# A change to a kernel

A Trainium2 kernel in Tile for eight cores. Each change is traced through the code before it is run; then its result is given, and at the end why.

## The inputs

From the reference program:

~~~python
kernel_name = 'mk_prb_d1_jaxref_r4_a5697a'
_drawn_inputs = setup_float32
def setup_float32(seed: int=0):
    np.random.seed(seed)
    _w = jnp.asarray
    def _L0_attn_setup():
        import jax, jax.numpy as jnp
        import numpy as np
        DIM = 256
        B, N = (8, 1024)
        EPS = 1e-06
        key = jax.random.key(0)
        k1, k2, k3, k4 = jax.random.split(key, 4)
        x = jax.random.normal(k1, (B, N, DIM), dtype=jnp.float32)
        s = 1.0 / np.sqrt(DIM)
        W_qkv = jax.random.uniform(k2, (3 * DIM, DIM), jnp.float32, -s, s)
        W_out = jax.random.uniform(k3, (DIM, DIM), jnp.float32, -s, s)
        b_out = jax.random.uniform(k4, (DIM,), jnp.float32, -s, s)
        return {'x': x, 'W_qkv': W_qkv, 'W_out': W_out, 'b_out': b_out}
    _L0_attn_in = _L0_attn_setup()
    def _L0_ffn_setup():
        import jax, jax.numpy as jnp
        import numpy as np
        B, T, C = (2, 128, 256)
        I = 1024
        E = 8
        K = 2
        key = jax.random.key(0)
        ks = jax.random.split(key, 8)
        s = 0.02
        return {'x': jax.random.normal(ks[0], (B, T, C), jnp.float32), 'Wr1': jax.random.normal(ks[1], (C, C // 4), jnp.float32) * s, 'br1': jnp.zeros((C // 4,), jnp.float32), 'Wr2': jax.random.normal(ks[2], (C // 4, E), jnp.float32) * s, 'br2': jnp.zeros((E,), jnp.float32), 'Ws1': jax.random.normal(ks[3], (C, I), jnp.float32) * s, 'bs1': jnp.zeros((I,), jnp.float32), 'Ws2': jax.random.normal(ks[4], (I, C), jnp.float32) * s, 'bs2': jnp.zeros((C,), jnp.float32), 'We1': jax.random.normal(ks[5], (E, C, I), jnp.float32) * s, 'be1': jnp.zeros((E, I), jnp.float32), 'We2': jax.random.normal(ks[6], (E, I, C), jnp.float32) * s, 'be2': jnp.zeros((E, C), jnp.float32)}
    _L0_ffn_in = _L0_ffn_setup()
    _d = {'L0_attn_x': _L0_attn_in['x'], 'L0_attn_W_qkv': _L0_attn_in['W_qkv'], 'L0_attn_W_out': _L0_attn_in['W_out'], 'L0_attn_b_out': _L0_attn_in['b_out'], 'L0_ffn_Wr1': _L0_ffn_in['Wr1'], 'L0_ffn_br1': _L0_ffn_in['br1'], 'L0_ffn_Wr2': _L0_ffn_in['Wr2'], 'L0_ffn_br2': _L0_ffn_in['br2'], 'L0_ffn_Ws1': _L0_ffn_in['Ws1'], 'L0_ffn_bs1': _L0_ffn_in['bs1'], 'L0_ffn_Ws2': _L0_ffn_in['Ws2'], 'L0_ffn_bs2': _L0_ffn_in['bs2'], 'L0_ffn_We1': _L0_ffn_in['We1'], 'L0_ffn_be1': _L0_ffn_in['be1'], 'L0_ffn_We2': _L0_ffn_in['We2'], 'L0_ffn_be2': _L0_ffn_in['be2']}
    _x0 = _d['L0_attn_x']
    _d['L0_attn_x'] = jax.random.normal(jax.random.fold_in(jax.random.key(0), 1), (8, 512, 256), dtype=_x0.dtype)
    del _x0
    return _d
def setup_float32(seed=0):
    import zlib
    import numpy as np
    out = dict(_drawn_inputs(seed))
    spreads = {'L0_ffn_br1': (0.0, 0.1),
     'L0_ffn_br2': (0.0, 0.1),
     'L0_ffn_bs1': (0.0, 0.1),
     'L0_ffn_bs2': (0.0, 0.1),
     'L0_ffn_be1': (0.0, 0.35),
     'L0_ffn_be2': (0.0, 0.1)}
    factors = {'L0_attn_W_qkv': 3.697, 'L0_attn_W_out': 3.624}
    for name, (base, spread) in spreads.items():
        noise = np.random.default_rng([zlib.crc32(name.encode()), seed]).standard_normal(out[name].shape)
        drawn = base * np.exp(spread * noise) if base else spread * noise
        out[name] = jnp.asarray(drawn.astype(out[name].dtype))
    for name, factor in factors.items():
        out[name] = (out[name] * factor).astype(out[name].dtype)
    return out
def setup_inputs():
    return {k: jnp.asarray(v).astype(jnp.bfloat16) for k, v in setup_float32(0).items()}
~~~

## The kernel

This version passes the check below.

~~~python
import concourse.bass as bass
from concourse import mybir
from concourse.libnrt import CoreAddress, get_dma_mask_from_physical, logical_to_physical_core_id
from concourse.masks import make_identity, make_upper_triangular
BF = mybir.dt.bfloat16
F32 = mybir.dt.float32
I32 = mybir.dt.int32
ALU = mybir.AluOpType
ACTF = mybir.ActivationFunctionType
AX = mybir.AxisListType
ET = mybir.EngineType
GROUPS = [list(range(8))]
E = 8
C2, POOL0, TS, NT = 118, 128, 32, 8
PLACES = (1, 2, 2, 1, 1, 1)
STARTS = [TS * sum(PLACES[:i]) for i in range(len(PLACES))]
SLOTS = POOL0 + TS * NT
MID = SLOTS // 2
FAR = 9000.0
def input_shard_spec():
    return {"L0_attn_x": (("core_a", "core_b", "hbm"), None, None)}
def kernel(tc, ins, outs):
    nc = tc.nc
    x = ins["L0_attn_x"]
    out = outs[0]
    mm = nc.tensor.matmul
    tr = nc.tensor.transpose
    V = nc.vector
    with (
        tc.manual_schedule(engines={ET.PE, ET.Activation, ET.DVE, ET.Pool}),
        tc.sbuf_pool(name="const", bufs=1) as cp,
        tc.sbuf_pool(name="work", bufs=4) as wp,
        tc.psum_pool(name="ph", bufs=3) as ph,
        tc.psum_pool(name="pa", bufs=1) as pa,
        tc.psum_pool(name="py", bufs=2) as py,
    ):
        xs = cp.tile([128, 4, 256], BF, name="xs")
        xv = x[0].rearrange("(t p) c -> p t c", p=128)
        nc.sync.dma_start(xs[:, 0, :], xv[:, 0, :])
        nc.scalar.dma_start(xs[:, 1, :], xv[:, 1, :])
        nc.sync.dma_start(xs[:, 2:4, :], xv[:, 2:4, :])
        wr1 = cp.tile([128, 2, 64], BF, name="wr1")
        nc.sync.dma_start(wr1[:], ins["L0_ffn_Wr1"].rearrange("(k p) j -> p k j", p=128))
        ws1 = cp.tile([128, 2, 1024], BF, name="ws1")
        nc.sync.dma_start(ws1[:], ins["L0_ffn_Ws1"].rearrange("(k p) i -> p k i", p=128))
        br1 = cp.tile([64, 1], BF, name="br1")
        nc.sync.dma_start(br1[:], ins["L0_ffn_br1"][:].unsqueeze(1))
        wr2 = cp.tile([65, 8], BF, name="wr2")
        nc.sync.dma_start(wr2[0:64, :], ins["L0_ffn_Wr2"][:, :])
        nc.sync.dma_start(wr2[64:65, :], ins["L0_ffn_br2"][:].unsqueeze(0))
        bs1 = cp.tile([128, 8], BF, name="bs1")
        nc.sync.dma_start(bs1[:], ins["L0_ffn_bs1"].rearrange("(p b) -> p b", b=8))
        wv = cp.tile([128, 2, 256], BF, name="wv")
        nc.sync.dma_start(wv[:], ins["L0_attn_W_qkv"][512:768, :].rearrange("(t p) c -> p t c", p=128))
        woT = cp.tile([128, 2, 256], BF, name="woT")
        nc.sync.dma_start_transpose(woT[:], ins["L0_attn_W_out"][:, :])
        ws2 = cp.tile([128, 8, 256], BF, name="ws2")
        nc.sync.dma_start(ws2[:], ins["L0_ffn_Ws2"].rearrange("(p b) c -> p b c", b=8))
        wqT = cp.tile([128, 2, 512], BF, name="wqT")
        nc.sync.dma_start_transpose(wqT[:], ins["L0_attn_W_qkv"][0:512, :])
        be1 = cp.tile([128, 8, 8], BF, name="be1")
        nc.sync.dma_start(be1[:], ins["L0_ffn_be1"].rearrange("e (p b) -> p e b", b=8))
        nc.scalar.preload_act_table(ACTF.Sqrt)
        warm = cp.tile([128, 512], BF, name="warm")
        V.memset(warm[:], 0.0)
        ident = cp.tile([128, 128], BF, name="ident")
        make_identity(nc, ident[:])
        utri = cp.tile([128, 128], BF, name="utri")
        make_upper_triangular(nc, utri[:], val=1.0, diag=False)
        iota8 = cp.tile([128, 8], F32, name="iota8")
        nc.gpsimd.iota(iota8[:], pattern=[[1, 8]], base=0, channel_multiplier=0, allow_small_or_imprecise_dtypes=True)
        riota = cp.tile([128, 8], F32, name="riota")
        nc.gpsimd.iota(riota[:], pattern=[[-1, 8]], base=7, channel_multiplier=0, allow_small_or_imprecise_dtypes=True)
        iota = cp.tile([128, SLOTS], BF, name="iota")
        nc.gpsimd.iota(iota[:], pattern=[[1, SLOTS]], base=1 - MID, channel_multiplier=0, allow_small_or_imprecise_dtypes=True)
        eps = cp.tile([128, 1], F32, name="eps")
        V.memset(eps[:], 1e-5)
        onesq = cp.tile([128, 128], BF, name="onesq")
        V.memset(onesq[:], 1.0)
        r1T = cp.tile([65, 512], BF, name="r1T")
        dsel = cp.tile([128, 4, SLOTS], BF, name="dsel")
        dgat = cp.tile([128, 4, SLOTS], BF, name="dgat")
        h2 = cp.tile([128, 8, 128], BF, name="h2")
        bsel = cp.tile([10, 128], BF, name="bsel")
        subv = cp.tile([128, 8], F32, name="subv")
        flov = cp.tile([128, 8], F32, name="flov")
        basev = cp.tile([128, 8], F32, name="basev")
        posv = cp.tile([128, 8], F32, name="posv")
        starts = cp.tile([128, 6], F32, name="starts")
        sizes = cp.tile([128, 6], F32, name="sizes")
        for c, (tile_, vals) in enumerate((
            (subv, [1e6, 1e6, float(C2), 0, 0, 0, 0, 0]),
            (flov, [0, 0, 0.5, 0, 0, 0, 0, 0]),
            (basev, [FAR + 1000.0, FAR + 1000.0, 0] + [float(C2)] * 5),
            (posv, [0] * 8),
            (starts, [float(v) for v in STARTS]),
            (sizes, [float(TS * v) for v in PLACES]),
        )):
            nc.gpsimd.memset(tile_[:], vals[-1])
            for i, v in enumerate(vals):
                if v != vals[-1]:
                    nc.gpsimd.memset(tile_[:, i : i + 1], v)
        b2 = cp.tile([10, 256], BF, name="b2")
        wvo = cp.tile([128, 2, 256], BF, name="wvo")
        xT = cp.tile([128, 2, 512], BF, name="xT")
        wup = py.tile([128, 2, 512], F32, name="wup", tag="y")
        for i in range(8):
            mm(wup[:, i % 2, :], warm[:, 0:128], warm[:], start=True, stop=True)
        xn = cp.tile([128, 4, 256], BF, name="xn")
        st = cp.tile([128, 4, 6], F32, name="st")
        mv = cp.tile([128, 4, 2], F32, name="mv")
        rstd = cp.tile([128, 4], F32, name="rstd")
        def stats(t):
            V.bn_stats(st[:, t, :], xs[:, t, :])
        def aggr(h):
            for t in (2 * h, 2 * h + 1):
                V.bn_aggr(mv[:, t, :], st[:, t, :])
            hv = slice(2 * h, 2 * h + 2)
            nc.scalar.activation(rstd[:, hv], mv[:, hv, 1], ACTF.Sqrt, bias=eps[:])
        def norm(h):
            hv = slice(2 * h, 2 * h + 2)
            V.reciprocal(rstd[:, hv], rstd[:, hv])
            for t in (2 * h, 2 * h + 1):
                V.tensor_scalar(xn[:, t, :], xs[:, t, :], mv[:, t, 0:1], rstd[:, t : t + 1], ALU.subtract, ALU.mult)
        def x_T(j, a, b):
            for t in range(a, b):
                for k in range(2):
                    tr(xtp[j][:, k, (t - a) * 128 : (t - a + 1) * 128], xn[:, t, k * 128 : (k + 1) * 128], ident[:])
        xtp = [ph.tile([128, 2, 128], BF, name=f"xtp{j}", tag="h") for j in range(2)]
        xtp.append(py.tile([128, 2, 256], BF, name="xtp2", tag="y"))
        stats(0)
        stats(1)
        aggr(0)
        stats(2)
        norm(0)
        x_T(0, 0, 1)
        nc.scalar.copy(xT[:, :, 0:128], xtp[0][:])
        x_T(1, 1, 2)
        stats(3)
        aggr(1)
        nc.scalar.preload_act_table(ACTF.Silu)
        V.tensor_copy(xT[:, :, 128:256], xtp[1][:])
        norm(1)
        nc.gpsimd.memset(r1T[64:65, :], 1.0)
        perm = cp.tile([1, 9], I32, name="perm")
        nc.gpsimd.memset(perm[:], 0)
        nc.gpsimd.dma_start(b2[0:8, :], ins["L0_ffn_be2"][:, :])
        nc.gpsimd.dma_start(b2[8:9, :], ins["L0_ffn_bs2"][:].unsqueeze(0))
        nc.gpsimd.dma_start(b2[9:10, :], ins["L0_attn_b_out"][:].unsqueeze(0))
        class Dense:
            def __init__(self, wa, wb, bias, last=True, rank=None):
                self.bias, self.last, self.hts, self.hps, self.yp = bias, last, {}, {}, None
                if rank is None:
                    self.w1 = lambda k, i: wa[:, k, i::8]
                    self.w2 = lambda i: wb[:, i, :]
                else:
                    self.w1 = lambda k, i: wa[:, bass.ds(rank, 1), k, i::8].squeeze(1)
                    self.w2 = lambda i: wb[:, bass.ds(rank, 1), i, :].squeeze(1)
            def fc1(self, i):
                hp = ph.tile([128, 512], F32, name="hp", tag="h")
                for k in range(2):
                    mm(hp[:], self.w1(k, i), xT[:, k, :], start=k == 0, stop=k == 1)
                self.act(i, hp[:])
            def fc1_part(self, i, a, b, hp=None):
                if a == 0:
                    self.hps[i] = ph.tile([128, 512], F32, name="hp", tag="h")[:] if hp is None else hp
                for k in range(2):
                    mm(self.hps[i][:, a:b], self.w1(k, i), xT[:, k, a:b], start=(a == 0 and k == 0), stop=k == 1, skip_group_check=True)
            def act(self, i, hp):
                h = wp.tile([128, 512], BF, name="h")
                nc.scalar.activation(h[:], hp, ACTF.Silu, bias=self.bias(i))
                self.hts[i] = h
            def fc2(self, i):
                if self.yp is None:
                    self.yp = py.tile([128, 4, 256], F32, name="yp", tag="y")
                for t in range(4):
                    mm(self.yp[:, t, :], self.hts[i][:, t * 128 : (t + 1) * 128], self.w2(i),
                       start=(i == 0 and t % 2 == 0), stop=(i == 7 and self.last), skip_group_check=True)
            def steps(self):
                out = []
                for i in range(10):
                    if i < 8:
                        out.append(lambda i=i: self.fc1(i))
                    if i >= 2:
                        out.append(lambda i=i: self.fc2(i - 2))
                return out
        acc = cp.tile([128, 4, 256], F32, name="acc")
        ob = cp.tile([128, 4, 256], BF, name="ob")
        sh = Dense(ws1, ws2, lambda i: bs1[:, i : i + 1])
        S = [lambda f=f, i=i: f(i) for f, i in (
            (sh.fc1, 4), (sh.fc1, 5), (sh.fc2, 0), (sh.fc2, 1), (sh.fc1, 6), (sh.fc2, 2), (sh.fc1, 7), (sh.fc2, 3),
            (sh.fc2, 4), (sh.fc2, 5), (sh.fc2, 6), (sh.fc2, 7))]
        pr = ph.tile([64, 512], F32, name="pr", tag="h")
        def router(a, b):
            for k in range(2):
                mm(pr[:, a:b], wr1[:, k, :], xT[:, k, a:b], start=(a == 0 and k == 0), stop=k == 1, skip_group_check=True)
        early = py.tile([128, 2, 512], F32, name="early", tag="y")
        def parts(blocks, a, b):
            for i in blocks:
                sh.fc1_part(i, a, b, early[:, i % 2, :] if i > 1 else None)
        router(0, 128)
        parts(range(4), 0, 128)
        router(128, 256)
        parts(range(2), 128, 256)
        x_T(2, 2, 4)
        parts(range(2, 4), 128, 256)
        V.tensor_copy(xT[:, :, 256:512], xtp[2][:])
        pw = pa.tile([128, 2, 256], F32, name="pw", tag="pl")
        for m in range(2):
            for k in range(2):
                mm(pw[:, m, :], wv[:, k, m * 128 : (m + 1) * 128], woT[:, k, :], start=k == 0, stop=k == 1)
        router(256, 512)
        V.memset(bsel[:], 0.0)
        V.tensor_copy(bsel[:, C2:POOL0], ident[0:10, 0:10])
        V.memset(h2[:, :, C2:POOL0], 0.0)
        V.tensor_scalar(r1T[0:64, :], pr[:], br1[:], 0.0, ALU.add, ALU.max)
        V.tensor_copy(wvo[:], pw[:])
        parts(range(4), 256, 512)
        for i in range(4):
            sh.act(i, sh.hps[i])
        pl = ph.tile([128, 4, 8], F32, name="pl", tag="h")
        for t in range(4):
            mm(pl[:, t, :], r1T[:, t * 128 : (t + 1) * 128], wr2[:], start=True, stop=True)
        lg = cp.tile([128, 4, 8], F32, name="lg")
        V.tensor_copy(lg[:], pl[:])
        mx = cp.tile([128, 4, 8], F32, name="mx")
        mi = cp.tile([128, 4, 8], mybir.dt.uint32, name="mi")
        for t in range(4):
            V.max(mx[:, t, :], lg[:, t, :])
        for t in range(4):
            V.max_index(mi[:, t, :], mx[:, t, :], lg[:, t, :])
        sm = cp.tile([128, 4, 8], F32, name="sm")
        V.tensor_tensor(sm[:], mx[:], mx[:, :, 0:1].to_broadcast([128, 4, 8]), ALU.subtract)
        mif = cp.tile([128, 4, 2], F32, name="mif")
        V.tensor_copy(mif[:], mi[:, :, 0:2])
        th = cp.tile([128, 4, 8], F32, name="th")
        nc.scalar.activation(th[:], sm[:], ACTF.Tanh, scale=0.5)
        sel = cp.tile([128, 2, 4, 8], F32, name="sel")
        iota8b = iota8[:].unsqueeze(1).to_broadcast([128, 4, 8])
        for j in range(2):
            V.tensor_tensor(sel[:, j], iota8b, mif[:, :, j : j + 1].to_broadcast([128, 4, 8]), ALU.is_equal)
        mb = cp.tile([128, 4, 8], BF, name="mb")
        V.tensor_tensor(mb[:], sel[:, 0], sel[:, 1], ALU.add)
        dn = cp.tile([128, 4, 8], F32, name="dn")
        V.tensor_scalar(dn[:], th[:], -1.0, 1.0, ALU.mult, ALU.add)
        V.reciprocal(dn[:], dn[:])
        for j in range(4):
            S[j]()
        pp = pa.tile([128, 5, 8], F32, name="pp", tag="pl")
        mm(pp[:, 0:4, :], utri[:], mb[:], start=True, stop=False, skip_group_check=True)
        for t in range(4):
            mm(pp[:, t + 1 : 5, :], onesq[:], mb[:, t : t + 1, :].to_broadcast([128, 4 - t, 8]), start=False, stop=t == 3, skip_group_check=True)
        S[4]()
        S[5]()
        S[6]()
        cnt = cp.tile([128, 5, 8], F32, name="cnt")
        V.tensor_copy(cnt[:], pp[:])
        ex = cp.tile([128, 4, 8], F32, name="ex")
        V.scalar_tensor_tensor(ex[:], th[:], 1.0, dn[:], ALU.add, ALU.mult)
        key = cp.tile([128, 8], F32, name="key")
        V.scalar_tensor_tensor(key[:], cnt[:, 4, :], 8.0, riota[:], ALU.mult, ALU.add)
        sme = cp.tile([128, 4], F32, name="sme")
        V.tensor_reduce(sme[:], ex[:], AX.X, ALU.add)
        cmp_ = cp.tile([128, 8, 8], F32, name="cmp_")
        V.tensor_tensor(cmp_[:], key[:].unsqueeze(1).to_broadcast([128, 8, 8]), key[:].unsqueeze(2).to_broadcast([128, 8, 8]), ALU.is_gt)
        V.reciprocal(sme[:], sme[:])
        rank = cp.tile([128, 8], F32, name="rank")
        V.tensor_reduce(rank[:], cmp_[:], AX.X, ALU.add)
        gd = cp.tile([128, 4], F32, name="gd")
        V.tensor_tensor(gd[:], ex[:, :, 0], ex[:, :, 1], ALU.subtract)
        R = cp.tile([128, 8, 8], F32, name="R")
        V.tensor_tensor(R[:], rank[:].unsqueeze(1).to_broadcast([128, 8, 8]), iota8[:].unsqueeze(2).to_broadcast([128, 8, 8]), ALU.is_equal)
        V.tensor_tensor(gd[:], gd[:], sme[:], ALU.mult)
        pe_ = cp.tile([1, 8, 8], F32, name="pe_")
        V.tensor_tensor(pe_[:], R[0:1], iota8[0:1].unsqueeze(1).to_broadcast([1, 8, 8]), ALU.mult)
        S[7]()
        S[8]()
        tp = cp.tile([128, 4], F32, name="tp")
        nc.scalar.activation(tp[:], gd[:], ACTF.Tanh, scale=0.25)
        nR = cp.tile([128, 8, 8], F32, name="nR")
        V.tensor_tensor(nR[:], R[:], cnt[:, 4, :].unsqueeze(1).to_broadcast([128, 8, 8]), ALU.mult)
        with nc.allow_low_precision(reason="small integers"):
            V.tensor_reduce(perm[:, 0:8], pe_[:], AX.X, ALU.add)
        _, er = nc.values_load_multi_w_load_instructions(
            perm[:, 0:3], engines=(ET.SP,), min_val=0, max_val=7,
            skip_runtime_bounds_check_because="a permutation of 0..7 built from compares")
        w1 = [cp.tile([128, 2, 1024], BF, name=f"w1_{r}") for r in range(9)]
        w2 = [cp.tile([128, 8, 256], BF, name=f"w2_{r}") for r in range(9)]
        def load(j, e, parts=(1, 2)):
            if 1 in parts:
                nc.sync.dma_start(w1[j][:], ins["L0_ffn_We1"][bass.ds(e, 1), :, :].rearrange("o (k p) i -> p (o k) i", p=128))
            if 2 in parts:
                nc.sync.dma_start(w2[j][:], ins["L0_ffn_We2"][bass.ds(e, 1), :, :].rearrange("o (p b) c -> p (o b) c", b=8))
        for r in (0, 2, 1):
            load(r, er[r])
        b1x = cp.tile([128, 8, 8, 8], F32, name="b1x")
        for r in range(E):
            nc.gpsimd.tensor_tensor(b1x[:, r], be1[:].rearrange("p e b -> p b e"), R[:, r, :].unsqueeze(1).to_broadcast([128, 8, 8]), ALU.mult)
        b1R = cp.tile([128, 8, 8], F32, name="b1R")
        nS = cp.tile([128, 8], F32, name="nS")
        V.tensor_reduce(nS[:], nR[:], AX.X, ALU.add)
        S[9]()
        exc = cp.tile([128, 8], F32, name="exc")
        V.tensor_tensor(exc[:], nS[:], subv[:], ALU.subtract)
        p12 = cp.tile([128, 2, 4], F32, name="p12")
        V.tensor_tensor(exc[:], exc[:], flov[:], ALU.max)
        V.tensor_scalar(exc[:, 2:3], exc[:, 2:3], 150.0, None, ALU.add)
        V.tensor_scalar(p12[:, 0], tp[:], 0.5, 0.5, ALU.mult, ALU.add)
        V.tensor_scalar(p12[:, 1], tp[:], -0.5, 0.5, ALU.mult, ALU.add)
        dpos = cp.tile([128, 5, 6], F32, name="dpos")
        V.tensor_tensor(dpos[:], starts[:].unsqueeze(1).to_broadcast([128, 5, 6]), exc[:, 2:7].unsqueeze(2).to_broadcast([128, 5, 6]), ALU.subtract)
        step = cp.tile([128, 5, 6], F32, name="step")
        def place(r):
            V.scalar_tensor_tensor(step[:, r - 2], dpos[:, r - 2], posv[:, r : r + 1], sizes[:], ALU.is_lt, ALU.mult,
                                   accum_out=posv[:, r + 1 : r + 2])
        wj = cp.tile([128, 2, 4, 8], F32, name="wj")
        w = cp.tile([128, 4, 8], F32, name="w")
        place(2)
        for j in range(2):
            V.tensor_tensor(wj[:, j], sel[:, j], p12[:, j].unsqueeze(2).to_broadcast([128, 4, 8]), ALU.mult)
        place(3)
        V.tensor_tensor(w[:], wj[:, 0], wj[:, 1], ALU.add)
        place(4)
        S[10]()
        S[11]()
        sc = cp.tile([128, 2, 4], F32, name="sc")
        qT = cp.tile([128, 2, 512], BF, name="qT")
        kk = cp.tile([128, 4, 256], BF, name="kk")
        for h in range(2):
            pq = ph.tile([128, 2, 256], F32, name="pq", tag="h")
            for t in range(2):
                for k in range(2):
                    mm(pq[:, t, :], xT[:, k, (2 * h + t) * 128 : (2 * h + t + 1) * 128], wqT[:, k, 256:512], start=k == 0, stop=k == 1)
            V.tensor_scalar(kk[:, 2 * h : 2 * h + 2, :], pq[:], 0.0, 1e-6, ALU.max, ALU.add)
        for m in range(2):
            pq = ph.tile([128, 512], F32, name="pq", tag="h")
            for k in range(2):
                mm(pq[:], wqT[:, k, m * 128 : (m + 1) * 128], xT[:, k, :], start=k == 0, stop=k == 1)
            V.tensor_scalar(qT[:, m, :], pq[:], 0.0, 1e-6, ALU.max, ALU.add)
        V.tensor_reduce(b1R[:], b1x[:], AX.X, ALU.add)
        xk = cp.tile([128, 2, 256], BF, name="xk")
        pk = ph.tile([128, 2, 256], F32, name="pk", tag="h")
        for m in range(2):
            for t in range(4):
                mm(pk[:, m, :], xn[:, t, m * 128 : (m + 1) * 128], kk[:, t, :], start=t == 0, stop=t == 3)
        nc.scalar.copy(xk[:], pk[:])
        ks = cp.tile([128, 2], BF, name="ks")
        pks = pa.tile([128, 2], F32, name="pks", tag="pl")
        for m in range(2):
            for t in range(4):
                mm(pks[:, m : m + 1], kk[:, t, m * 128 : (m + 1) * 128], onesq[:, 0:1], start=t == 0, stop=t == 3)
        V.tensor_copy(ks[:], pks[:])
        def shared(t):
            V.tensor_tensor(acc[:, t, :], sh.yp[:, t, :], xs[:, t, :], ALU.add)
        offb = cp.tile([128, 8], F32, name="offb")
        tt = cp.tile([1, 5, 5], F32, name="tt")
        y8 = cp.tile([128, 8, 8], F32, name="y8")
        rt = cp.tile([1, 5], F32, name="rt")
        offE = cp.tile([128, 8], F32, name="offE")
        oh = cp.tile([1, 5, 6], F32, name="oh")
        sE = cp.tile([128, 4, 8], F32, name="sE")
        sx = cp.tile([128, 2, 32], F32, name="sx")
        pexp = cp.tile([1, 5], I32, name="pexp")
        s0 = cp.tile([128, 8], F32, name="s0")
        bump = cp.tile([128, 8], F32, name="bump")
        ovr = cp.tile([1, 8], F32, name="ovr")
        some = cp.tile([1, 8], F32, name="some")
        place(5)
        shared(0)
        place(6)
        V.tensor_scalar(some[:], exc[0:1, :], 0.0, None, ALU.is_gt)
        V.tensor_tensor(tt[:], posv[0:1, 3:8].unsqueeze(1).to_broadcast([1, 5, 5]), starts[0:1, 1:6].unsqueeze(2).to_broadcast([1, 5, 5]), ALU.is_le)
        V.tensor_tensor(offb[:], posv[:], basev[:], ALU.add)
        V.tensor_reduce(rt[:], tt[:], AX.X, ALU.add)
        V.tensor_tensor(y8[:], R[:].rearrange("p r e -> p e r"), offb[:].unsqueeze(1).to_broadcast([128, 8, 8]), ALU.mult)
        V.tensor_tensor(oh[:], rt[:].unsqueeze(2).to_broadcast([1, 5, 6]), iota8[0:1, 0:6].unsqueeze(1).to_broadcast([1, 5, 6]), ALU.is_equal)
        V.tensor_reduce(offE[:], y8[:], AX.X, ALU.add)
        V.tensor_tensor(oh[:], oh[:], perm[:, 2:8].unsqueeze(1).to_broadcast([1, 5, 6]), ALU.mult)
        shared(1)
        with nc.allow_low_precision(reason="small integers"):
            V.tensor_reduce(pexp[:], oh[:], AX.X, ALU.add)
        V.tensor_tensor(sE[:], cnt[:, 0:4, :], offE[:].unsqueeze(1).to_broadcast([128, 4, 8]), ALU.add)
        shared(2)
        V.tensor_tensor(sx[:], sel[:].rearrange("p j t e -> p j (t e)"),
                        sE[:].rearrange("p t e -> p (t e)").unsqueeze(1).to_broadcast([128, 2, 32]), ALU.mult)
        shared(3)
        _, et = nc.values_load_multi_w_load_instructions(
            pexp[:], engines=(ET.SP,), min_val=0, max_val=7, skip_runtime_bounds_check_because="an expert, from compares")
        b1s = cp.tile([128, NT // 4, 1024], BF, name="b1s")
        owner = [j for j, n in enumerate(PLACES) for _ in range(n)]
        for j in range(len(PLACES)):
            e = er[2] if j == 0 else et[j - 1]
            for n in range(NT):
                if owner[n] == j:
                    nc.sync.dma_start(b1s[TS * (n % 4) : TS * (n % 4 + 1), n // 4, :],
                                      ins["L0_ffn_be1"][bass.ds(e, 1), :].to_broadcast([TS, 1024]))
            if j:
                load(2 + j, e, (1,))
        for j in range(1, len(PLACES)):
            load(2 + j, et[j - 1], (2,))
        dj = cp.tile([128, 2, 4, SLOTS], BF, name="dj")
        def dispatch():
            for t in range(4):
                for j in range(2):
                    V.tensor_scalar(dj[:, j, t, :], iota[:], sc[:, j, t : t + 1], p12[:, j, t : t + 1], ALU.is_equal, ALU.mult)
            V.tensor_tensor(dgat[:], dj[:, 0], dj[:, 1], ALU.add)
            V.tensor_scalar(dsel[:], dgat[:], 0.0, None, ALU.is_gt)
            V.tensor_copy(dgat[:, :, C2 : C2 + 8], w[:])
            V.memset(dgat[:, :, C2 + 8 : POOL0], 1.0)
        wov = cp.tile([128, 4, 6], F32, name="wov")
        def overflow_flag():
            lim = cp.tile([1, 2, 8], F32, name="lim")
            V.tensor_tensor(lim[:, 0], riota[0:1, :], ovr[:], ALU.mult)
            V.scalar_tensor_tensor(lim[:, 1], iota8[0:1, :], -1.0, ovr[:], ALU.add, ALU.mult)
            flag = cp.tile([1, 2], I32, name="flag")
            with nc.allow_low_precision(reason="small integers"):
                V.tensor_reduce(flag[:], lim[:], AX.X, ALU.max)
            V.tensor_scalar(flag[:, 0:1], flag[:, 0:1], -1, 5, ALU.mult, ALU.add)
            return flag
        def overflow_gates():
            gov = cp.tile([128, 2, 4], F32, name="gov")
            V.tensor_scalar(gov[:], sc[:], SLOTS - MID + 0.5, None, ALU.is_gt)
            V.scalar_tensor_tensor(gov[:], sc[:], FAR + 900.0 - MID, gov[:], ALU.is_lt, ALU.mult)
            V.tensor_tensor(gov[:], gov[:], p12[:], ALU.mult)
            for j in range(2):
                V.tensor_tensor(wj[:, j], sel[:, j], gov[:, j].unsqueeze(2).to_broadcast([128, 4, 8]), ALU.mult)
            wo_ = cp.tile([128, 4, 8], F32, name="wo_")
            V.tensor_tensor(wo_[:], wj[:, 0], wj[:, 1], ALU.add)
            wox = cp.tile([128, 4, 6, 8], F32, name="wox")
            for t in range(4):
                V.tensor_tensor(wox[:, t], R[:, 2:8, :], wo_[:, t, :].unsqueeze(1).to_broadcast([128, 6, 8]), ALU.mult)
            V.tensor_reduce(wov[:].rearrange("p t r -> p (t r)"), wox[:].rearrange("p t r e -> p (t r) e"), AX.X, ALU.add)
        D0 = Dense(w1[0], w2[0], lambda i: b1R[:, 0, i : i + 1])
        S = D0.steps()
        S[0]()
        S[1]()
        mo = cp.tile([128, 2, 256], BF, name="mo")
        pk = ph.tile([128, 2, 256], F32, name="pk", tag="h")
        for m in range(2):
            for k in range(2):
                mm(pk[:, m, :], xk[:, k, m * 128 : (m + 1) * 128], wvo[:, k, :], start=k == 0, stop=k == 1)
        nc.scalar.copy(mo[:], pk[:])
        pd = pa.tile([128, 4], F32, name="pd", tag="pl")
        for t in range(4):
            for k in range(2):
                mm(pd[:, t : t + 1], qT[:, k, t * 128 : (t + 1) * 128], ks[:, k : k + 1], start=k == 0, stop=k == 1)
        z = cp.tile([128, 4], F32, name="z")
        V.tensor_scalar(z[:], pd[:], 1e-6, None, ALU.add)
        wR = cp.tile([128, 4, 2], F32, name="wR")
        wx = cp.tile([128, 4, 2, 8], F32, name="wx")
        V.tensor_reduce(s0[:], sx[:].rearrange("p j (t e) -> p (j t) e", e=8), AX.X, ALU.add)
        V.tensor_tensor(ovr[:], offb[0:1, :], nS[0:1, :], ALU.add)
        V.tensor_scalar(bump[:], s0[:], C2 - 0.5, float(POOL0 - C2), ALU.is_gt, ALU.mult)
        V.scalar_tensor_tensor(ovr[:], ovr[:], SLOTS - POOL0 + C2 + 0.5, some[:], ALU.is_gt, ALU.mult)
        V.reciprocal(z[:], z[:])
        V.scalar_tensor_tensor(sc[:].rearrange("p j t -> p (j t)"), s0[:], 1.0 - MID, bump[:], ALU.add, ALU.add)
        S[2]()
        S[3]()
        S[4]()
        patt = py.tile([128, 4, 256], F32, name="patt", tag="y")
        for t in range(4):
            for k in range(2):
                mm(patt[:, t, :], qT[:, k, t * 128 : (t + 1) * 128], mo[:, k, :], start=k == 0, stop=k == 1)
        dispatch()
        for t in range(4):
            V.tensor_tensor(wx[:, t], R[:, 0:2, :], w[:, t, :].unsqueeze(1).to_broadcast([128, 2, 8]), ALU.mult)
        V.tensor_reduce(wR[:].rearrange("p t r -> p (t r)"), wx[:].rearrange("p t r e -> p (t r) e"), AX.X, ALU.add)
        for t in range(4):
            V.scalar_tensor_tensor(acc[:, t, :], patt[:, t, :], z[:, t : t + 1], acc[:, t, :], ALU.mult, ALU.add)
        for j in range(5, 11):
            S[j]()
        xg = cp.tile([128, 2, SLOTS], BF, name="xg")
        def gather(m):
            gp = ph.tile([128, SLOTS], F32, name="gp", tag="h")
            for t in range(4):
                mm(gp[:], xn[:, t, m * 128 : (m + 1) * 128], dsel[:, t, :], start=t == 0, stop=t == 3)
            V.tensor_copy(xg[:, m, :], gp[:])
        gT = cp.tile([128, SLOTS // 128, 512], BF, name="gT")
        def gates_T(c0, c1):
            gps = ph.tile([128, c1 - c0, 512], BF, name="gps", tag="h")
            for c in range(c0, c1):
                for t in range(4):
                    tr(gps[:, c - c0, t * 128 : (t + 1) * 128], dgat[:, t, c * 128 : (c + 1) * 128], ident[:])
            V.tensor_copy(gT[:, c0:c1, :], gps[:])
        ys = cp.tile([128, SLOTS // 128, 256], BF, name="ys")
        hbs = {}
        def r2_fc1(g):
            hp = ph.tile([128, 4, 128], F32, name="hp", tag="h")
            for i in range(4):
                for k in range(2):
                    mm(hp[:, i, :], w1[2][:, k, 4 * g + i :: 8], xg[:, k, 0:POOL0], start=k == 0, stop=k == 1)
            hb = wp.tile([128, 4, 128], F32, name="hb", tag="hb")
            V.tensor_tensor(hb[:], hp[:], b1R[:, 2, 4 * g : 4 * g + 4].unsqueeze(2).to_broadcast([128, 4, 128]), ALU.add)
            hbs[g] = hb
        def r2_act(g):
            nc.scalar.activation(h2[:, 4 * g : 4 * g + 4, 0:C2], hbs[g][:, :, 0:C2], ACTF.Silu)
        def r2_fc2():
            y = pa.tile([128, 256], F32, name="y2", tag="pl")
            mm(y[:], bsel[:], b2[:], start=True, stop=False)
            for i in range(8):
                mm(y[:], h2[:, i, :], w2[2][:, i, :], start=False, stop=i == 7)
            V.tensor_copy(ys[:, 0, :], y[:])
        hq = cp.tile([128, NT // 4, 1024], BF, name="hq")
        h4 = cp.tile([128, NT // 4, 8, 128], BF, name="h4")
        def sm_fc1(b, g):
            hp = ph.tile([128, 512], F32, name="hp", tag="h")
            for k in range(2):
                for n in range(4):
                    o = n * TS
                    mm(hp[o : o + TS, :], xg[:, k, POOL0 + b * 128 + o : POOL0 + b * 128 + o + TS],
                       w1[2 + owner[4 * b + n]][:, k, g * 512 : (g + 1) * 512],
                       start=k == 0, stop=k == 1, tile_position=(0, o), skip_group_check=True)
            hb = wp.tile([128, 512], F32, name="hb", tag="hb")
            V.tensor_tensor(hb[:], hp[:], b1s[:, b, g * 512 : (g + 1) * 512], ALU.add)
            hbs[b, g] = hb
        def sm_act(b, g):
            nc.scalar.activation(hq[:, b, g * 512 : (g + 1) * 512], hbs[b, g][:], ACTF.Silu)
        def sm_T(b):
            pt = ph.tile([128, 8, 128], BF, name="ptq", tag="h")
            for i in range(8):
                tr(pt[:, i, :], hq[:, b, i::8], ident[:])
            V.tensor_copy(h4[:, b], pt[:])
        def sm_fc2(b):
            y = (ph if b else pa).tile([128, 256], F32, name="y4", tag="h" if b else "pl")
            for i in range(8):
                for n in range(4):
                    o = n * TS
                    mm(y[o : o + TS, :], h4[:, b, i, o : o + TS], w2[2 + owner[4 * b + n]][:, i, :],
                       start=i == 0, stop=i == 7, tile_position=(0, o), skip_group_check=True)
            V.tensor_copy(ys[:, 1 + b, :], y[:])
        yl = {}
        hh = cp.tile([128, 2, 8, 256], BF, name="hh")
        def r1_fc1(h, i):
            hp = ph.tile([128, 256], F32, name="hp", tag="h")
            for k in range(2):
                mm(hp[:], w1[1][:, k, i::8], xT[:, k, h * 256 : (h + 1) * 256], start=k == 0, stop=k == 1)
            nc.scalar.activation(hh[:, h, i, :], hp[:], ACTF.Silu, bias=b1R[:, 1, i : i + 1])
        def r1_fc1q(q, i):
            hp = ph.tile([128, 128], F32, name="hp", tag="h")
            for k in range(2):
                mm(hp[:], w1[1][:, k, i::8], xT[:, k, q * 128 : (q + 1) * 128], start=k == 0, stop=k == 1)
            nc.scalar.activation(hh[:, 1, i, (q - 2) * 128 : (q - 1) * 128], hp[:], ACTF.Silu, bias=b1R[:, 1, i : i + 1])
        def r1_fc2(t, i):
            if i == 0:
                yl[t] = (pa if t == 2 else py).tile([128, 256], F32, name="yl", tag="pl" if t == 2 else "y")
            mm(yl[t][:], hh[:, t // 2, i, (t % 2) * 128 : (t % 2 + 1) * 128], w2[1][:, i, :], start=i == 0, stop=i == 7)
        def final(t):
            V.scalar_tensor_tensor(ob[:, t, :], yl[t][:], wR[:, t, 1:2], acc[:, t, :], ALU.mult, ALU.add)
        def into_acc(t, psum, gate):
            V.scalar_tensor_tensor(acc[:, t, :], psum, wR[:, t, gate : gate + 1], acc[:, t, :], ALU.mult, ALU.add)
        S[11]()
        gather(0)
        S[12]()
        gather(1)
        S[13]()
        gates_T(0, 2)
        r2_fc1(0)
        S[14]()
        r2_fc1(1)
        S[15]()
        gates_T(2, 3)
        r2_act(0)
        r2_act(1)
        for t in range(3):
            into_acc(t, D0.yp[:, t, :], 0)
        r1_fc1(0, 0)
        r1_fc1(0, 1)
        r2_fc2()
        into_acc(3, D0.yp[:, 3, :], 0)
        r1_fc1(0, 2)
        sm_fc1(0, 0)
        sm_fc1(0, 1)
        r1_fc1(0, 3)
        sm_act(0, 0)
        sm_act(0, 1)
        for i in range(3):
            r1_fc2(0, i)
        sm_fc1(1, 0)
        sm_fc1(1, 1)
        flag = overflow_flag()
        r1_fc1(0, 4)
        sm_act(1, 0)
        sm_act(1, 1)
        for i in range(2):
            r1_fc2(1, i)
        sm_T(0)
        r1_fc1(0, 5)
        r1_fc2(1, 2)
        r1_fc2(0, 3)
        r1_fc2(1, 3)
        r1_fc1(0, 6)
        r1_fc2(0, 4)
        r1_fc2(1, 4)
        sm_T(1)
        lo, hi = (
            nc.values_load(flag[:, j : j + 1], engines=(ET.PE, ET.Activation, ET.DVE, ET.Pool, ET.SP), min_val=0, max_val=5 + j,
                           skip_runtime_bounds_check_because="ranks from compares of 0..7")
            for j in range(2)
        )
        r1_fc1(0, 7)
        r1_fc2(0, 5)
        r1_fc2(1, 5)
        r1_fc1q(2, 0)
        r1_fc2(0, 6)
        r1_fc2(1, 6)
        r1_fc2(0, 7)
        into_acc(0, yl[0][:], 1)
        r1_fc2(1, 7)
        def past(r):
            return nc.values_load(perm[:, bass.ds(r + 2, 1)], engines=(ET.SP,), min_val=0, max_val=7,
                                  skip_runtime_bounds_check_because="a permutation of 0..7, then 0")
        load(8, past(lo))
        with tc.If(hi > 0, preferred_fallthrough_block=True):
            overflow_gates()
            with tc.For_i(lo, hi) as rr:
                dd = Dense(w1[8], w2[8], lambda i: b1R[:, 2:8, i][:, bass.ds(rr, 1)])
                for f in dd.steps():
                    f()
                for t in range(4):
                    V.scalar_tensor_tensor(acc[:, t, :], dd.yp[:, t, :], wov[:, t, bass.ds(rr, 1)], acc[:, t, :], ALU.mult, ALU.add)
                load(8, past(rr + 1))
        for i in range(1, 4):
            r1_fc1q(2, i)
        sm_fc2(0)
        into_acc(1, yl[1][:], 1)
        sm_fc2(1)
        r1_fc1q(2, 4)
        comb = {}
        def combine(t, c):
            if t % 2 == 0 and c == 0:
                comb[t] = py.tile([128, 2, 256], F32, name="comb", tag="y")
                comb[t + 1] = comb[t]
            mm(comb[t][:, t % 2, :], gT[:, c, t * 128 : (t + 1) * 128], ys[:, c, :], start=(c == 0 and t % 2 == 0), stop=c == 2,
               skip_group_check=True)
        def add(t):
            V.tensor_tensor((ob if t < 2 else acc)[:, t, :], comb[t][:, t % 2, :], acc[:, t, :], ALU.add)
        for t in range(4):
            for c in range(2):
                combine(t, c)
            if t % 2:
                for u in (t - 1, t):
                    combine(u, 2)
                for u in (t - 1, t):
                    add(u)
                r1_fc1q(2, 4 + t)
                r1_fc1q(*((2, 6) if t == 1 else (3, 0)))
        for i in range(8):
            r1_fc2(2, i)
            if i < 7:
                r1_fc1q(3, i + 1)
        final(2)
        for n in range(2):
            cs = slice(n * 128, (n + 1) * 128)
            yh = py.tile([128, 128], F32, name="yh", tag="y")
            for i in range(8):
                mm(yh[:], hh[:, 1, i, 128:256], w2[1][:, i, cs], start=i == 0, stop=i == 7)
            V.scalar_tensor_tensor(ob[:, 3, cs], yh[:], wR[:, 3, 1:2], acc[:, 3, cs], ALU.mult, ALU.add)
        every = cp.tile([128, 8, 4, 256], BF, name="every")
        outv = out.rearrange("r (t p) c -> p r t c", p=128)
        pieces = [(t, t + 1) for t in range(4)]
        with tc.collective(replica_groups=GROUPS, shared_outs=[every[:]], sems=len(pieces)) as cc:
            for arm in tc.SwitchCoreId(engines=[ET.Pool, ET.SP], n=128):
                me = arm.logical % 8
                phys = [logical_to_physical_core_id(arm.logical - me + r, arm.node_id_4) for r in range(8)]
                to = CoreAddress.from_physical(phys[0])
                mask = [get_dma_mask_from_physical(p, phys[0]) for p in phys]
                if me == 0:
                    cc.wait_entry_barrier(synchronizes=[])
                for ch, (a, b) in enumerate(pieces):
                    if me:
                        cc.remote_dma(every[:, me, a:b, :], ob[:, a:b, :], remote_sem=cc.sems[ch], pid=to.pnc,
                                      routing_id=to.rid, dma_engine_mask=mask[me])
                    else:
                        nc.gpsimd.dma_start(outv[:, 0, a, :], ob[:, a, :])
                        cc.wait_inc(cc.sems[ch], sum(bin(mk).count("1") for mk in mask[1:]), acquire=[every[:, 1:8, a:b, :]])
                        for t in range(a, b):
                            nc.sync.dma_start(outv[:, 1:8, t, :], every[:, 1:8, t, :])
~~~

## The check

Each version is built for the chip and then run in the instruction-level simulator with its race detector on. The run must end, and the outputs must be finite and agree with the reference within bounds. A version can fail by a data race, a semaphore race, a deadlock, NaN or inf, wrong values, a read of memory that it has not written, or a refusal by the build. The simulator fills memory that was never written with NaN and refuses most reads of bytes that still belong to an earlier tile. Tile gives a tile its slot at its first write; tiles of one tag take their slots in the order in which the code first writes them, while other ready work may be reordered; a deadlock over slots is found when the kernel is built. The race detector takes semaphore waits and drains, with what follows from them, as order. Queue order serves between TensorE's matmuls and transposes, except in the row-tile case below; on another engine it does not order a compute instruction's write after an earlier compute instruction's read, whatever the distance. It also counts as data races, when nothing orders them, two engines on one PSUM bank and 32-partition quadrant, reads included; two matmuls from different row tiles of one tiling mode into one bank and quadrant; and two Pool instructions in which different Q7 cores both read or both write the same 16 partitions, the cores being counted from each operand's start partition. A wait on an engine's compute instruction covers its earlier compute instructions. Most reads of SBUF or PSUM bytes last written under another tensor's name are refused, padding included.

## Change 1, to the kernel above

~~~diff
--- before.py
+++ after.py
@@ -142,7 +142,7 @@
         V.tensor_copy(xT[:, :, 128:256], xtp[1][:])
         norm(1)
         nc.gpsimd.memset(r1T[64:65, :], 1.0)
-        perm = cp.tile([1, 9], I32, name="perm")
+        perm = cp.tile([1, 10], I32, name="perm")
         nc.gpsimd.memset(perm[:], 0)
         nc.gpsimd.dma_start(b2[0:8, :], ins["L0_ffn_be2"][:, :])
         nc.gpsimd.dma_start(b2[8:9, :], ins["L0_ffn_bs2"][:].unsqueeze(0))
@@ -284,8 +284,8 @@
         _, er = nc.values_load_multi_w_load_instructions(
             perm[:, 0:3], engines=(ET.SP,), min_val=0, max_val=7,
             skip_runtime_bounds_check_because="a permutation of 0..7 built from compares")
-        w1 = [cp.tile([128, 2, 1024], BF, name=f"w1_{r}") for r in range(9)]
-        w2 = [cp.tile([128, 8, 256], BF, name=f"w2_{r}") for r in range(9)]
+        w1 = [cp.tile([128, 2, 1024], BF, name=f"w1_{r}") for r in range(10)]
+        w2 = [cp.tile([128, 8, 256], BF, name=f"w2_{r}") for r in range(10)]
         def load(j, e, parts=(1, 2)):
             if 1 in parts:
                 nc.sync.dma_start(w1[j][:], ins["L0_ffn_We1"][bass.ds(e, 1), :, :].rearrange("o (k p) i -> p (o k) i", p=128))
@@ -296,7 +296,7 @@
         b1x = cp.tile([128, 8, 8, 8], F32, name="b1x")
         for r in range(E):
             nc.gpsimd.tensor_tensor(b1x[:, r], be1[:].rearrange("p e b -> p b e"), R[:, r, :].unsqueeze(1).to_broadcast([128, 8, 8]), ALU.mult)
-        b1R = cp.tile([128, 8, 8], F32, name="b1R")
+        b1R = cp.tile([128, 9, 8], F32, name="b1R")
         nS = cp.tile([128, 8], F32, name="nS")
         V.tensor_reduce(nS[:], nR[:], AX.X, ALU.add)
         S[9]()
@@ -337,7 +337,7 @@
             for k in range(2):
                 mm(pq[:], wqT[:, k, m * 128 : (m + 1) * 128], xT[:, k, :], start=k == 0, stop=k == 1)
             V.tensor_scalar(qT[:, m, :], pq[:], 0.0, 1e-6, ALU.max, ALU.add)
-        V.tensor_reduce(b1R[:], b1x[:], AX.X, ALU.add)
+        V.tensor_reduce(b1R[:, 0:8, :], b1x[:], AX.X, ALU.add)
         xk = cp.tile([128, 2, 256], BF, name="xk")
         pk = ph.tile([128, 2, 256], F32, name="pk", tag="h")
         for m in range(2):
@@ -407,7 +407,7 @@
             V.tensor_scalar(dsel[:], dgat[:], 0.0, None, ALU.is_gt)
             V.tensor_copy(dgat[:, :, C2 : C2 + 8], w[:])
             V.memset(dgat[:, :, C2 + 8 : POOL0], 1.0)
-        wov = cp.tile([128, 4, 6], F32, name="wov")
+        wov = cp.tile([128, 4, 7], F32, name="wov")
         def overflow_flag():
             lim = cp.tile([1, 2, 8], F32, name="lim")
             V.tensor_tensor(lim[:, 0], riota[0:1, :], ovr[:], ALU.mult)
@@ -429,7 +429,8 @@
             wox = cp.tile([128, 4, 6, 8], F32, name="wox")
             for t in range(4):
                 V.tensor_tensor(wox[:, t], R[:, 2:8, :], wo_[:, t, :].unsqueeze(1).to_broadcast([128, 6, 8]), ALU.mult)
-            V.tensor_reduce(wov[:].rearrange("p t r -> p (t r)"), wox[:].rearrange("p t r e -> p (t r) e"), AX.X, ALU.add)
+            for t in range(4):
+                V.tensor_reduce(wov[:, t, 0:6], wox[:, t], AX.X, ALU.add)
         D0 = Dense(w1[0], w2[0], lambda i: b1R[:, 0, i : i + 1])
         S = D0.steps()
         S[0]()
@@ -611,14 +612,20 @@
                                   skip_runtime_bounds_check_because="a permutation of 0..7, then 0")
         load(8, past(lo))
         with tc.If(hi > 0, preferred_fallthrough_block=True):
+            load(9, past(lo + 1))
             overflow_gates()
-            with tc.For_i(lo, hi) as rr:
-                dd = Dense(w1[8], w2[8], lambda i: b1R[:, 2:8, i][:, bass.ds(rr, 1)])
+            yo = py.tile([128, 4, 256], F32, name="yo", tag="y")
+            def past_pool(rr, j):
+                dd = Dense(w1[j], w2[j], lambda i: b1R[:, 2:9, i][:, bass.ds(rr, 1)])
+                dd.yp = yo
                 for f in dd.steps():
                     f()
                 for t in range(4):
                     V.scalar_tensor_tensor(acc[:, t, :], dd.yp[:, t, :], wov[:, t, bass.ds(rr, 1)], acc[:, t, :], ALU.mult, ALU.add)
-                load(8, past(rr + 1))
+            past_pool(lo, 8)
+            with tc.For_i(lo + 1, hi) as rr:
+                past_pool(rr, 9)
+                load(9, past(rr + 1))
         for i in range(1, 4):
             r1_fc1q(2, i)
         sm_fc2(0)
~~~

### Trace

1. The hunks in order.
   - `perm` grows from [1, 9] to [1, 10] I32.
   - `w1` and `w2` gain a tenth tile each, `w1_9` and `w2_9` (4096 bytes a partition each).
   - `b1R` grows from [128, 8, 8] to [128, 9, 8], and its reduce writes rows 0:8 only.
   - `wov` grows from [128, 4, 6] to [128, 4, 7], and its one reduce becomes four, into `wov[:, t, 0:6]`.
   - The overflow block now issues `load(9, past(lo + 1))`, allocates `yo` in `py` tag `y`, peels rank `lo` with tiles 8, and loops from `lo + 1` to `hi` with tiles 9.

2. Space. Per partition, large items first: nine pairs of expert weights 73728, `every` 16384, `ws1`+`ws2` 8192, `hh` 8192, `hq`+`h4` 8192, `work` tags `h` 4096 and `hb` 8192, `dj` 6144, `dsel`+`dgat` 6144, `acc`+`ob` 6144, `b1s` 4096, `xg`+`gT`+`ys` 6144. With the other activations and small tiles the sum is near 187 KB. Adding 8192 gives about 195 KB. The Trainium skill's SBUF page leaves roughly 208 KiB (212992 bytes) usable after the DMA scratch, so the margin stays above 15 KB.

3. `perm`. `nc.gpsimd.memset(perm[:], 0)` covers all ten entries. The reduce into `perm[:, 0:8]` comes later under the same name, so entries 8 and 9 hold 0. Could an index leave the tile? `lo` has bounds 0..5, so `past(lo + 1)` reads entry `lo + 3`, at most 8. `past(rr + 1)` reads `rr + 3`. With `rr` at most 5 from `hi`'s maximum 6 that is 8; if the bound is taken from the start's maximum 6, it is 9. Both are inside ten entries, and the loaded value is within 0..7.

4. What `lo` and `hi` are. `lim[:, 0]` is (7 − r) where rank r overflows, and `flag[0]` becomes 5 − max, which is rmin − 2. `lim[:, 1]` is (r − 1), so `hi` is rmax − 1. With no overflow, `lo` is 5 and `hi` 0; `load(8, past(5))` reads `perm[7]`, and `tc.If(hi > 0)` skips the block. With overflow at rank 4 alone, `lo` = 2 and `hi` = 3. With ranks 3 to 7, `lo` = 1 and `hi` = 6.

5. The peeled rank. `past_pool(lo, 8)` uses weights loaded by `load(8, past(lo))`, which is expert `perm[lo + 2]`. Its bias is `b1R[:, 2:9, i][:, bass.ds(lo, 1)]`, row `lo + 2`, and its gate is column `lo` of `wov`, which is made from `R[:, 2:8, :]`. All three name the same rank. For `lo` = 1: `perm[3]`, bias row 3, gate of rank 3.

6. The loop, `lo` = 1 and `hi` = 6. Before it, `load(9, past(2))` brings `perm[4]`. First trip `rr` = 2: bias row 4, gate column 2 (rank 4), then `load(9, past(3))` brings `perm[5]`. Middle trip `rr` = 3: rank 5. Last trip `rr` = 5: bias row 7, column 5, rank 7; then `past(6)` reads `perm[8]` = 0, a harmless prefetch of expert 0. Ranks 3 to 7 are each added once.

7. Zero trips. For `hi` = `lo` + 1 the loop is `For_i(3, 3)` in the example. Before the change every entry into the block gave at least one trip; now a single overflowing rank gives none. Would a body run anyway? If it did at `hi` = 6, `wov` column 6 and `b1R` row 8 would be read unwritten. An ordinary counted loop over an empty range runs no body, but no printed line shows the entry test. The Trainium skill does not say. This matters only when a core overflows with exactly one rank.

8. Does the block run here? The router's weights are scaled by 0.02 and `L0_ffn_br2` has spread 0.1, so the bias dominates the logits and two experts take most tokens. Those are the dense ranks 0 and 1. Rank 2 has `C2` = 118 places and the rest share 256 pool slots. `ovr` is raised only past that, so the block is probably skipped on this input, though the counts cannot be formed by hand.

9. `b1R` and `wov` reads. `V.tensor_reduce(b1R[:, 0:8, :], b1x[:], ...)` matches [128, 8, 8]. Row 8 is never written. Static readers use rows 0, 1 and 2. Dynamic readers use `lo + 2` or `rr + 2`, at most 7 in a trip that should run. `wox[:, t]` is [128, 6, 8] and reduces along X into [128, 6]; columns 0:6 are written in all four rows before `past_pool`. All operands are F32 in SBUF on the Vector engine, so no low-precision check applies.

10. PSUM slots. Tag `y` has two slots of two banks. Before the block, `yl[0]` has its last reader in `into_acc(0, yl[0][:], 1)`, while `yl[1]` is still read after the block. `yo`, [128, 4, 256] F32, is 4096 bytes and takes the freed slot. Is a second slot wanted inside? `dd.yp = yo` makes `if self.yp is None` false, so no further `y` tile is made there. Afterwards `comb[0]` takes the slot that `yo` gives back, and `into_acc(1, ...)` frees the other for `comb[2]`. No cycle over slots appears.

11. Accumulation in the reused `yo`. Each pass starts with i = 0, t = 0 and t = 2 under `start`. By the Trainium skill's PSUM page, such a matmul clears the written bits over its whole 2 KiB bank on the quadrants written; t = 1 and t = 3 then find clear bits and overwrite. The old sums from the previous rank vanish as they should. The Vector reads of `yo` precede the next pass's matmuls by Tile's dependency on that tile, and by the loop's back-edge barrier between trips.

12. Weights in flight. `w1[8]` is written once now, and its readers are in the peeled pass. `w1[9]` and `w2[9]` are first written by `load(9, ...)` in the block, before any reader. The in-loop `load(9, ...)` follows that trip's matmuls in the trace, so the write after read is tracked on the tile, and the next trip stands behind the barrier. `lo` was loaded on PE, Activation, DVE, Pool and SP, so each engine using it has it. The `wp` tag `h` (four slots) and `ph` tag `h` (three) see the same rolling pattern as before in each pass.

13. Weighing. No printed line yields a certain fault. Shapes, index bounds, ranks, slots and space all close. The riskiest new access is the dynamic `wov`/`b1R` read at `rr` from a start of `lo + 1`; the widened tiles close its static bound, and `For_i(lo + 1, hi)` closes it at run time provided an empty range is skipped. The remaining doubt is the builder's treatment of that start expression and of zero trips. The forecast is a pass.

Verdict before the run: it passes the check (chance of passing: 81 in 100).

### Result

The version passed the check.

## Why change 1 passed

A near version deadlocked:

~~~text
concourse.bass_interp.DeadlockException: Deadlock detected!
Tile yp_971 (needed by I-933, BassTileConditionalBlock from kernel.py::614) is waiting for a slot of tag 'y' of pool 'py' (bufs=2); only 1 of that tag's slots is held (by yl_863), but this control-flow block can't start until as many are free as its body uses.
If the tiles on a line above must be live at the same time, raise bufs= for their tag or give some of them another tag.
Core 0, ins I-1138, InstMatmult from kernel.py::542 deadlocked waiting for instruction I-1013, InstMatmult from kernel.py::162 to start in instruction I-1138
[cut]
~~~

From that version to this one:

~~~diff
--- before.py
+++ after.py
@@ -615,6 +615,8 @@
             load(9, past(lo + 1))
             overflow_gates()
+            yo = py.tile([128, 4, 256], F32, name="yo", tag="y")
             def past_pool(rr, j):
                 dd = Dense(w1[j], w2[j], lambda i: b1R[:, 2:9, i][:, bass.ds(rr, 1)])
+                dd.yp = yo
                 for f in dd.steps():
                     f()
~~~

The tightest place is tag `y` of `py`, which has `bufs=2`. At `with tc.If(hi > 0, preferred_fallthrough_block=True)` one slot is still held by `yl[1]`, because its last reader, `into_acc(1, yl[1][:], 1)`, stands after the block. One slot is therefore free.

The message states the rule: a control-flow block can't start until as many slots are free as its body uses. Here the body uses one: `yo` is created once, and `dd.yp = yo` makes `if self.yp is None` false in both `past_pool(lo, 8)` and the looped `past_pool(rr, 9)`.

The near version lacks those two lines. Each of the two `Dense` objects then makes its own `yp` of tag `y`, so the body counts two, and the one free slot is not enough. The message fits: `yp_971`, needed by the conditional block I-933, waits with "only 1 of that tag's slots is held (by yl_863)", and `yl_863` is likely `yl[1]`. The block waits for that slot, and the release lies behind the block.

The kernel before the change had one `Dense` in the block, inside `For_i`, so one `yp` sufficed.

Sharing `yo` is sound for the sums. Every pass opens each of its two banks with `start`, at t = 0 and t = 2 of i = 0, and by the Trainium skill's PSUM page that clears the bank's written bits, so old sums are overwritten.

On a chip. No chip run of this version is shown, and a pass in the simulator leaves that open.

The trace in hindsight. The forecast was right. Step 10 decided it: it counted two slots, saw `yl[1]` held across the block, and closed the demand with `dd.yp = yo`. Step 11 closed the reuse of the banks. Step 8 is false about the pool: `V.tensor_scalar(exc[:, 2:3], exc[:, 2:3], 150.0, None, ALU.add)` makes `place(2)` give rank 2 at least 160 of the 256 pool slots (the places that start at 0, 32 and 96), so ranks 3 to 7 share at most 96 and its reason for a skipped block does not hold.

Step 13 ranked the dynamic `wov`/`b1R` read as riskiest; the near run shows that the slot demand was the narrow place.

The result settles that the build accepts the `lo + 1` start and finds room for the slots and the tenth weight pair. Step 8 rested on a guess that the block is skipped; nothing printed shows whether it ran, so the looped ranks of step 6 and the empty range of step 7 may be not run.

To carry over. When a loop trip is peeled inside a Tile control-flow block, count the tiles of each tag that the whole block now creates, at most the tag's `bufs`, against the slots free at its entry, including any tile whose last reader stands after the block.
